# First image's prologue: repeated cell-sum and logit columns, a new order of side work on TensorE and ScalarE, and the low half of the first-layer weights moved to Pool

A Trainium2 kernel in raw Bass, reviewed for correctness before it was run.

## The reference

~~~python
import numpy as np
import jax
import jax.numpy as jnp
def _softmax(x, axis=-1):
    return jax.nn.softmax(x, axis=axis)
def _gelu(x):
    return jax.nn.gelu(x, approximate=True)
def _silu(x):
    return jax.nn.silu(x)
def _sigmoid(x):
    return jax.nn.sigmoid(x)
def _layernorm(x, axis=-1, eps=1e-05):
    m = jnp.mean(x, axis=axis, keepdims=True)
    v = jnp.var(x, axis=axis, keepdims=True)
    return (x - m) / jnp.sqrt(v + eps)
def _scatter_add(tgt, idx, src, axis=0):
    return tgt.at[idx].add(src)
def _segment_sum(src, seg, n):
    return jax.ops.segment_sum(src, seg, n)
kernel_name = 'mk_metaformer_d1_conv_nchw384_r4_bbacc4'
def setup_inputs(seed: int=0):
    np.random.seed(seed)
    _w = jnp.asarray
    def _rec_inputs():
        import jax
        import jax.numpy as jnp
        _gk = jax.random.key(seed)
        x = -0.0001372 + 0.9999 * jax.random.normal(jax.random.fold_in(_gk, 1), (4, 96, 56, 56), jnp.float32)
        return x
    x = _rec_inputs()
    def _L0_conv_setup():
        import jax, jax.numpy as jnp
        import numpy as np
        SP = 8
        def unfold3(x):
            b, c, hc, wc = x.shape
            xp = jnp.pad(x, ((0, 0), (0, 0), (1, 1), (1, 1)))
            return jnp.stack([xp[:, :, i:i + hc, j:j + wc] for i in range(3) for j in range(3)], axis=2)
        def fold3(y):
            b, _, hc, wc = y.shape
            yp = jnp.pad(y, ((0, 0), (0, 0), (1, 1), (1, 1)))
            out = jnp.zeros((b, hc, wc), y.dtype)
            for k2, (i, j) in enumerate([(i, j) for i in range(3) for j in range(3)]):
                out = out + yp[:, k2, 2 - i:2 - i + hc, 2 - j:2 - j + wc]
            return out
        def _stoken_forward(xs, qkv_w, proj_w, proj_b):
            B, C, H, W = xs.shape
            heads = 8
            hd = C // heads
            hh, ww = (H // SP, W // SP)
            n, p = (hh * ww, SP * SP)
            scale = C ** (-0.5)
            xg = xs.reshape(B, C, hh, SP, ww, SP)
            pix = xg.transpose(0, 2, 4, 3, 5, 1).reshape(B, n, p, C)
            sf = xg.mean(axis=(3, 5))
            sf9 = unfold3(sf).reshape(B, C, 9, n).transpose(0, 3, 1, 2)
            aff = jax.nn.softmax(jnp.einsum('bnpc,bnck->bnpk', pix, sf9) * scale, axis=-1)
            aff = jax.lax.stop_gradient(aff)
            aff_sum = fold3(aff.sum(2).transpose(0, 2, 1).reshape(B, 9, hh, ww))[:, None]
            sft = jnp.einsum('bnpc,bnpk->bnck', pix, aff)
            sft = fold3(sft.transpose(0, 2, 3, 1).reshape(B * C, 9, hh, ww)).reshape(B, C, hh, ww)
            sft = sft / (aff_sum + 1e-12)
            qkv = jnp.einsum('oc,bchw->bohw', qkv_w, sft).reshape(B, heads, 3 * hd, n)
            q, k, v = jnp.split(qkv, 3, axis=2)
            attn = jnp.einsum('bhdn,bhdm->bhnm', k, q) * hd ** (-0.5)
            attn = jax.nn.softmax(attn, axis=-2)
            out = jnp.einsum('bhdn,bhnm->bhdm', v, attn).reshape(B, C, hh, ww)
            out = jnp.einsum('oc,bchw->bohw', proj_w, out) + proj_b[None, :, None, None]
            sf9 = unfold3(out).reshape(B, C, 9, n).transpose(0, 3, 1, 2)
            pix_out = jnp.einsum('bnck,bnpk->bncp', sf9, aff)
            return pix_out.reshape(B, hh, ww, C, SP, SP).transpose(0, 3, 1, 4, 2, 5).reshape(B, C, H, W)
        key = jax.random.key(seed)
        ks = jax.random.split(key, 3)
        B, C, H, W = (4, 96, 56, 56)
        xs = jax.random.normal(ks[0], (B, C, H, W), jnp.float32)
        xl = jnp.zeros((1,), jnp.float32)
        qkv_w = jax.random.normal(ks[1], (3 * C, C), jnp.float32) * 0.02
        proj_w = jax.random.normal(ks[2], (C, C), jnp.float32) * 0.02
        proj_b = jnp.zeros((C,), jnp.float32)
        return {'xs': xs, 'xl': xl, 'qkv_w': qkv_w, 'proj_w': proj_w, 'proj_b': proj_b}
    _L0_conv_all = _L0_conv_setup()
    _L0_conv_in = {k: v for k, v in _L0_conv_all.items() if k in ('xl', 'qkv_w', 'proj_w', 'proj_b')}
    del _L0_conv_all
    def _L0_ffn_setup():
        import jax, jax.numpy as jnp
        import numpy as np
        NUM_EXPERTS = 4
        TOP_K = 2
        DIM = 96
        HID = 4 * DIM
        key = jax.random.key(seed)
        ks = jax.random.split(key, 5)
        B, S = (16, 512)
        scale_in = 1.0 / np.sqrt(DIM)
        scale_hid = 1.0 / np.sqrt(HID)
        return {'x': jax.random.normal(ks[0], (B, S, DIM), dtype=jnp.float32), 'gate_w': jax.random.normal(ks[1], (DIM, NUM_EXPERTS), dtype=jnp.float32) * scale_in, 'gate_b': jnp.zeros((NUM_EXPERTS,), dtype=jnp.float32), 'w1': jax.random.normal(ks[2], (NUM_EXPERTS, DIM, HID), dtype=jnp.float32) * scale_in, 'b1': jnp.zeros((NUM_EXPERTS, HID), dtype=jnp.float32), 'w2': jax.random.normal(ks[3], (NUM_EXPERTS, HID, DIM), dtype=jnp.float32) * scale_hid, 'b2': jnp.zeros((NUM_EXPERTS, DIM), dtype=jnp.float32)}
    _L0_ffn_all = _L0_ffn_setup()
    _L0_ffn_in = {k: v for k, v in _L0_ffn_all.items() if k in ('gate_w', 'gate_b', 'w1', 'b1', 'w2', 'b2')}
    del _L0_ffn_all
    return {'x': x, 'L0_conv_xl': _L0_conv_in['xl'], 'L0_conv_qkv_w': _L0_conv_in['qkv_w'], 'L0_conv_proj_w': _L0_conv_in['proj_w'], 'L0_conv_proj_b': _L0_conv_in['proj_b'], 'L0_ffn_gate_w': _L0_ffn_in['gate_w'], 'L0_ffn_gate_b': _L0_ffn_in['gate_b'], 'L0_ffn_w1': _L0_ffn_in['w1'], 'L0_ffn_b1': _L0_ffn_in['b1'], 'L0_ffn_w2': _L0_ffn_in['w2'], 'L0_ffn_b2': _L0_ffn_in['b2']}
def reference(x, L0_conv_xl, L0_conv_qkv_w, L0_conv_proj_w, L0_conv_proj_b, L0_ffn_gate_w, L0_ffn_gate_b, L0_ffn_w1, L0_ffn_b1, L0_ffn_w2, L0_ffn_b2):
    import jax
    import jax.numpy as jnp
    def _L0_conv_ref(xs, xl, qkv_w, proj_w, proj_b):
        import jax, jax.numpy as jnp
        import numpy as np
        SP = 8
        def unfold3(x):
            b, c, hc, wc = x.shape
            xp = jnp.pad(x, ((0, 0), (0, 0), (1, 1), (1, 1)))
            return jnp.stack([xp[:, :, i:i + hc, j:j + wc] for i in range(3) for j in range(3)], axis=2)
        def fold3(y):
            b, _, hc, wc = y.shape
            yp = jnp.pad(y, ((0, 0), (0, 0), (1, 1), (1, 1)))
            out = jnp.zeros((b, hc, wc), y.dtype)
            for k2, (i, j) in enumerate([(i, j) for i in range(3) for j in range(3)]):
                out = out + yp[:, k2, 2 - i:2 - i + hc, 2 - j:2 - j + wc]
            return out
        def _stoken_forward(xs, qkv_w, proj_w, proj_b):
            B, C, H, W = xs.shape
            heads = 8
            hd = C // heads
            hh, ww = (H // SP, W // SP)
            n, p = (hh * ww, SP * SP)
            scale = C ** (-0.5)
            xg = xs.reshape(B, C, hh, SP, ww, SP)
            pix = xg.transpose(0, 2, 4, 3, 5, 1).reshape(B, n, p, C)
            sf = xg.mean(axis=(3, 5))
            sf9 = unfold3(sf).reshape(B, C, 9, n).transpose(0, 3, 1, 2)
            aff = jax.nn.softmax(jnp.einsum('bnpc,bnck->bnpk', pix, sf9) * scale, axis=-1)
            aff = jax.lax.stop_gradient(aff)
            aff_sum = fold3(aff.sum(2).transpose(0, 2, 1).reshape(B, 9, hh, ww))[:, None]
            sft = jnp.einsum('bnpc,bnpk->bnck', pix, aff)
            sft = fold3(sft.transpose(0, 2, 3, 1).reshape(B * C, 9, hh, ww)).reshape(B, C, hh, ww)
            sft = sft / (aff_sum + 1e-12)
            qkv = jnp.einsum('oc,bchw->bohw', qkv_w, sft).reshape(B, heads, 3 * hd, n)
            q, k, v = jnp.split(qkv, 3, axis=2)
            attn = jnp.einsum('bhdn,bhdm->bhnm', k, q) * hd ** (-0.5)
            attn = jax.nn.softmax(attn, axis=-2)
            out = jnp.einsum('bhdn,bhnm->bhdm', v, attn).reshape(B, C, hh, ww)
            out = jnp.einsum('oc,bchw->bohw', proj_w, out) + proj_b[None, :, None, None]
            sf9 = unfold3(out).reshape(B, C, 9, n).transpose(0, 3, 1, 2)
            pix_out = jnp.einsum('bnck,bnpk->bncp', sf9, aff)
            return pix_out.reshape(B, hh, ww, C, SP, SP).transpose(0, 3, 1, 4, 2, 5).reshape(B, C, H, W)
        return _stoken_forward(xs, qkv_w, proj_w, proj_b)
    def _L0_ffn_ref(x, gate_w, gate_b, w1, b1, w2, b2):
        import jax, jax.numpy as jnp
        import numpy as np
        NUM_EXPERTS = 4
        TOP_K = 2
        DIM = 96
        HID = 4 * DIM
        scores = jnp.einsum('bsd,de->bse', x, gate_w) + gate_b
        probs = jax.nn.softmax(scores, axis=-1)
        topk_vals, topk_idx = jax.lax.top_k(probs, TOP_K)
        mask = jnp.sum(jax.nn.one_hot(topk_idx, NUM_EXPERTS, dtype=probs.dtype), axis=-2)
        masked = probs * mask
        masked = masked / (jnp.sum(masked, axis=-1, keepdims=True) + 1e-09)
        h = jax.nn.gelu(jnp.einsum('bsd,edh->ebsh', x, w1) + b1[:, None, None, :], approximate=False)
        y = jnp.einsum('ebsh,ehd->ebsd', h, w2) + b2[:, None, None, :]
        out = jnp.einsum('bse,ebsd->bsd', masked, y)
        return out
    def _gn(v, G=32, eps=1e-05):
        B_, C_, H_, W_ = v.shape
        g = v.reshape(B_, G, C_ // G, H_, W_)
        m = jnp.mean(g, axis=(2, 3, 4), keepdims=True)
        s = jnp.var(g, axis=(2, 3, 4), keepdims=True)
        return ((g - m) / jnp.sqrt(s + eps)).reshape(v.shape)
    def _ln_c(v, eps=1e-06):
        m = jnp.mean(v, axis=1, keepdims=True)
        s = jnp.var(v, axis=1, keepdims=True)
        return (v - m) / jnp.sqrt(s + eps)
    def _ln_t(v, eps=1e-05):
        m = jnp.mean(v, axis=-1, keepdims=True)
        s = jnp.var(v, axis=-1, keepdims=True)
        return (v - m) / jnp.sqrt(s + eps)
    def _to_tokens(v):
        B_, C_, H_, W_ = v.shape
        return v.reshape(B_, C_, H_ * W_).transpose(0, 2, 1)
    def _from_tokens(t, like):
        B_, C_, H_, W_ = like.shape
        return t.transpose(0, 2, 1).reshape(B_, C_, H_, W_)
    x = x + _L0_conv_ref(_ln_c(x), L0_conv_xl, L0_conv_qkv_w, L0_conv_proj_w, L0_conv_proj_b)
    t = _to_tokens(x)
    t = t + _L0_ffn_ref(_ln_t(t), L0_ffn_gate_w, L0_ffn_gate_b, L0_ffn_w1, L0_ffn_b1, L0_ffn_w2, L0_ffn_b2)
    x = _from_tokens(t, x)
    return x
_drawn_inputs = setup_inputs
def setup_inputs(seed=0):
    import zlib
    import numpy as np
    out = dict(_drawn_inputs(seed))
    spreads = {'L0_conv_proj_b': (0.0, 0.1),
     'L0_ffn_gate_b': (0.0, 0.1),
     'L0_ffn_b1': (0.0, 0.1),
     'L0_ffn_b2': (0.0, 0.1)}
    factors = {'L0_conv_qkv_w': 8.0, 'L0_conv_proj_w': 8.0}
    for name, (base, spread) in spreads.items():
        noise = np.random.default_rng([zlib.crc32(name.encode()), seed]).standard_normal(out[name].shape)
        drawn = base * np.exp(spread * noise) if base else spread * noise
        out[name] = jnp.asarray(drawn.astype(out[name].dtype))
    for name, factor in factors.items():
        out[name] = (out[name] * factor).astype(out[name].dtype)
    return out
~~~

## The kernel before

This version passed the check below.

Parts that the change does not touch are left out, as marked.

~~~python
from contextlib import ExitStack
import numpy as np
import concourse.bass as bass
from concourse import mybir
F32 = mybir.dt.float32
F16 = mybir.dt.float16
I32 = mybir.dt.int32
ALU = mybir.AluOpType
ACT = mybir.ActivationFunctionType
AX = mybir.AxisListType
B, C, H, W = 4, 96, 56, 56
SP = 8
G = H // SP
GP = G + 2
N = G * G
K9 = 3 * GP
CELL = SP * SP
PT = 2 * CELL
T = (N + 1) // 2
TR = G
PAIRS = (G + 1) // 2
TU = 4
UT = TU * PT
UNITS = (T + TU - 1) // TU
IMG = H * W
TOK = B * IMG
HEADS = 8
HD = C // HEADS
HALF = 64
ZONE = 32
GROUPS = HEADS * ZONE // 128
E = 4
HID = 4 * C
CH = HID // 128
CB = C + 1
WS = 64.0
BANK = 512
NEG = -1.0e30
AW = GP * GP + GP
CE = C + E
XC = CE + 2
NP = GP * GP
XR = C + G
NLOG = K9 + E
HALF_T = (0, 2 * TR, T)
QUARTER_T = (0, 7, 14, 20, T)
FIRST_T = (0, 2 * TU, T)
NORMAL = {3: 3, 4: 4, 8: 5, 10: 6}
FIRST_NORMAL = {3: 3, 4: 4, 9: 5, 10: 6}
LAST_NORMAL = {3: 3, 6: 4, 9: 5, 12: 6}
SLOTS = (UNITS - 1) * E + 1
RING = 5
ALL = B * SLOTS
def adds_first(b, slot):
    return b + 1 < B and (11 <= slot < (18 if b + 2 < B else SLOTS - 2) or b > 0 and slot in (1, 2))
def own_unit(b, slot):
    return (FIRST_NORMAL if b == 0 else NORMAL if b + 1 < B else LAST_NORMAL).get(slot)
def tokens_of(t):
    return min(PT, IMG - t * PT)
# ... lines 60 to 63 left out
def unit_tokens(u):
    return min(UT, IMG - u * UT)
def row_tiles(k):
    return range(k * TR, min(T, k * TR + TR))
def pieces(t):
# ... lines 69 to 80 left out
def constants():
# ... lines 82 to 86 left out
    order = np.tile(np.arange(E)[None], (128, 1))
# ... lines 88 to 92 left out
    col = np.tile(np.arange(GP), 3)
    near = np.where(np.abs(col[None] - (np.arange(G) + 1)[:, None]) <= 1, 0.0, NEG)
    near = np.tile(np.concatenate([near, np.zeros((G, E))], axis=1), (1, G))
    return (table.astype(np.float32), row.astype(np.float32), cells.astype(np.float32), near.astype(np.float32))
def build(nc, x, xtok, table, inner, cells, near, wqkv, wproj, bproj, projx, gate_w, gate_b, w1, b1, w2, b2, out):
    with ExitStack() as ctx:
        def sb(name, shape, dt=F32):
            return ctx.enter_context(nc.sbuf_tensor(name, shape, dt))
        def sem(name):
            return ctx.enter_context(nc.semaphore(name))
# ... lines 103 to 192 left out
        stage = h32[:].rearrange("p i c n -> p (i c n)")
        w1_st = stage[0:C, 0:E * HID]
        w2_st = stage[:, E * HID:E * HID + E * CH * C]
        w1_last = stage[0:C - 1, E * HID + E * CH * C:2 * E * HID + E * CH * C]
        ps = ctx.enter_context(nc.psum_tensor("ps", [128, 8, BANK], F32))
        names = """
            tab_in small_in gatew_in weights_in w1_in near_in cells_in xa_in0 xa_in1 xa_in2 xa_in3
            xb_in0 xb_in1 xb_in2 xb_in3
            xch_in b2_moved out_stored
            turned aff_turned zeros_set pool_set ident16_set gatew_done gatew_set w1_taken w1_moved w_hi weights_set
            cell_ready stats_done pixels_done shifted exp_ready scale_ready aff_ready affr_ready aff_tanh
            aff_hi aff_lo prob_tanh prob_ready so_hi so_mid norm_ready xs_ready xhi_ready xlo_third xlo_ready
            gate_shifted gate_exp gate_ready
            side_done side_act side_dve z_done hh_ready h_ready hl_ready y_done sum_done
            norm1_step norm2_step deviation_step attn_step gate_step last_unit_step""".split()
        S = {n: sem(n) for n in names}
        Y, SIDE = 6, 7
        IDLE = 2
        READER = {"SF": "act", "CEN": "act", "LOG": "dve", "SFT": "dve", "AFT": "act", "SUPT": "act", "QKV": "dve",
                  "SCO": "dve", "PRT": "act", "HEA": "dve", "HET": "act", "PRO": "dve", "PIX": "dve"}
        ROTATE = (SIDE, Y, 5, 4, 3)
        first = ([(0, "SF", k) for k in range(4)] + [(0, "CEN", 0)] + [(0, "LOG", k) for k in range(4)]
                 + [(0, "SFT", 0), (0, "AFT", 0), (0, "SUPT", 0), (0, "AFT", 1), (0, "QKV", 0), (0, "AFT", 2),
                    (0, "SCO", 0), (0, "AFT", 3), (0, "PRT", 0), (0, "HEA", 0), (0, "HET", 0), (0, "PRO", 0),
                    (0, "PRO", 1)] + [(0, "PIX", u) for u in range(UNITS)])
        then = {(0, "QKV", 0): [((1, "SF", 0), 0, 0, 2)], (0, "SCO", 0): [((1, "SF", 0), 0, 1, 2)],
                (0, "PRO", 1): [((1, "SF", 1), 1, 0, 2)], (0, "PIX", 3): [((1, "SF", 1), 1, 1, 2)],
                (0, "PIX", 4): [((1, "SF", 2), 0, 0, 1)],
                (0, "PIX", 5): [((1, "SF", 3), 1, 0, 1), ((1, "CEN", 0), 0, 0, 1)],
                (0, "PIX", 6): [((1, "LOG", 0), Y, 0, 1), ((1, "LOG", 1), SIDE, 0, 2)]}
        PIXELS = (5, 4, 3, SIDE, 5, 4, 3)
        BEFORE = []
        for n, v in enumerate(first):
            BEFORE += [(v, PIXELS[v[2]] if v[1] == "PIX" else ROTATE[n % 5], 0, 1)] + then.get(v, [])
        BETWEEN = [((1, "LOG", 1), SIDE, 1, 2)]
        EARLY = {(3, 1): (1, "SFT", 0, 0, 4), (4, 0): (1, "SFT", 0, 1, 4), (4, 1): (1, "SFT", 0, 2, 4),
                 (5, 0): (1, "SFT", 0, 3, 4), (5, 1): (1, "SUPT", 0), (6, 0): (1, "QKV", 0), (6, 1): (1, "SCO", 0),
                 (8, 1): (1, "PRT", 0), (9, 0): (1, "HEA", 0), (9, 1): (1, "HET", 0), (10, 0): (1, "PRO", 0),
                 (10, 1): (1, "PRO", 1)}
        EARLY.update({(11 + u, 1): (1, "PIX", u) for u in range(UNITS)})
        TABLE = {**EARLY, (12, 0): (2, "SF", 0), (14, 0): (2, "SF", 1), (16, 0): (2, "SF", 2), (18, 0): (2, "SF", 3),
                 (18, 1): (2, "CEN", 0), (19, 0): (2, "LOG", 0), (20, 0): (2, "LOG", 1), (21, 0): (2, "LOG", 2),
                 (22, 0): (2, "LOG", 3)}
        SHORT = EARLY
        BETWEEN_PRODUCTS = ("SF", "LOG")
# ... lines 238 to 258 left out
        bank_of = {v: bank for v, bank in visits}
        def place(v):
            return ps[:, bank_of[v], :]
        def reader_of(v):
# ... lines 263 to 273 left out
        def sum_bank(i):
            return SIDE if i == ALL - 2 else Y
        def half_tiles(k):
            return HALF_T[k], HALF_T[k + 1]
        def logit_tiles(b, k):
            return half_tiles(k) if b == 1 else (QUARTER_T[k], QUARTER_T[k + 1])
        def last_logits(b):
            return (b, "LOG", 1 if b == 1 else 3)
        def project_rows(k):
            return (range(0, 5), range(5, G))[k]
        class Steps:
            def __init__(self, engine, name):
                self.engine, self.sem, self.n = engine, S[name], 0
            def mark(self, ins):
                ins.then_inc(self.sem, 1)
                self.n += 1
            def settle(self):
                self.engine.wait_ge(self.sem, self.n)
            def link(self, ins):
# ... lines 293 to 320 left out
        def _(sp):
            def load_tokens(b):
                for part, t0, t1 in (("a", 0, T // 2), ("b", T // 2, T)):
                    sp.dma_start(xt[:, b, t0:t1, :], xtok[:, b, t0:t1, :]).then_inc(S[f"x{part}_in{b}"], 16)
            def load_channels(b):
                sp.dma_start(xch[0:C, 0:IMG], x[:, b * IMG:(b + 1) * IMG]).then_inc(S["xch_in"], 16)
            load_tokens(0)
            load_channels(0)
            load_tokens(1)
            sp.wait_ge(S["pool_set"], 2)
            sp.dma_start(aoT[C:CB, :], inner).then_inc(S["near_in"], 16)
            load_tokens(2)
            sp.wait_ge(S["side_done"], number[(0, "LOG", 3)] + 1)
            load_channels(1)
            load_tokens(3)
            sp.wait_ge(S["weights_set"], 1)
            sp.dma_start(b2_hl[1:2, :], b2_low[:]).then_inc(S["b2_moved"], 16)
            sp.wait_ge(S["w_hi"], 4)
            sp.dma_start(w1_a[C:128, :], w1_a[0:ZONE, :]).then_inc(S["w1_moved"], 16)
            sp.dma_start(w1_b[C:128, :], w1_a[ZONE:2 * ZONE, :]).then_inc(S["w1_moved"], 16)
            for c in range(CH):
                sp.dma_start(w1_c[(c + 1) * ZONE:(c + 2) * ZONE, :, :],
                             w1_a[2 * ZONE:C, :].rearrange("p (e h) -> p e h", e=E)[:, :, c * 128:(c + 1) * 128]
                             ).then_inc(S["w1_moved"], 16)
            def turn_tokens(b, u):
                sp.wait_ge(S["xhi_ready"], b * G + u + 1)
                sp.wait_ge(S["xlo_ready"], b * G + u + 1)
                n = b * UNITS + u
                if n >= RING:
                    sp.wait_ge(S["z_done"], slots_up_to(n - RING))
                sp.wait_ge(S["turned"], n * 16)
                t0, t1 = tiles(u)[0], tiles(u)[-1] + 1
                sp.dma_start(xhl[:, n % RING, 0:t1 - t0, :, :], x16[:, t0:t1, :, :], transpose=True
                             ).then_inc(S["turned"], 16)
            def turn_affinities(b):
                sp.wait_ge(S["aff_hi"], 2 * b + 2)
                sp.wait_ge(S["aff_lo"], b + 1)
                sp.wait_ge(S["side_done"], number[(b - 1, "PIX", UNITS - 1)] + 1)
                sp.dma_start(affT[:], aff16[:], transpose=True).then_inc(S["aff_turned"], 16)
            def store(b, u):
                first, n = b * IMG + u * UT, unit_tokens(u)
                sp.wait_ge(S["sum_done"], b * SLOTS + min(SLOTS, (u + 1) * E))
                sp.dma_start(out[first:first + n, :].rearrange("(t p) c -> p t c", p=min(n, PT)),
                             rows_of(b, u)[:, :, 0:C]).then_inc(S["out_stored"], 16)
            sp.wait_ge(S["pool_set"], 8)
            turn_tokens(0, 0)
            turn_tokens(0, 1)
# ... lines 368 to 385 left out
        def _(pool):
            for n, (what, value) in enumerate((
                    (ones16[:], 1.0), (aoT[:], 0.0), (vT[:], 1.0), (qm[:], 0.0), (gw[:], 0.0), (aff16[:], 0.0),
                    (x16[:, :, 2, 0:ZONE], 0.0), (xs[:, :, C - 1:C], 1.0))):
                pool.memset(what, value).then_inc(S["pool_set"], 1)
                pool.wait_ge(S["pool_set"], n + 1)
            def affinity_weights(b):
                pool.wait_ge(S["affr_ready"], 2 * b + 2)
# ... lines 394 to 413 left out
            def deviation(b):
# ... lines 415 to 424 left out
                pool.wait_ge(S["tab_in"], 16)
                pool.wait_ge(S["side_done"], number[(b - 1, "SF", 3)] + 1)
                pool.tensor_tensor(cellw[:], rstd.unsqueeze(2).to_broadcast([PT, T, 2]),
                                   onehot.unsqueeze(1).to_broadcast([PT, T, 2]), ALU.mult
                                   ).then_inc(S["cell_ready"], 1)
            def pixel_deviation(b, k):
                t0, t1 = FIRST_T[k], FIRST_T[k + 1]
                m, rstd = momp[:, :, t0:t1], rstd2[:, t0:t1]
                pool.wait_ge(S["pixels_done"], 2 * (b - 1) + k + 1)
                pool.wait_ge(S["xs_ready"], b * G if k else (b - 1) * G + 2)
                pool.wait_ge(S["gate_shifted"], b)
                ps1.mark(pool.tensor_tensor(m[:, 4, :], st2[:, t0:t1, 1], st2[:, t0:t1, 4], ALU.add))
                variance(ps1, st2[:, t0:t1, :], m, 1e-5)
                newton_begin(ps1, rstd, m[:, 3, :], seedp[:, t0:t1])
                for _ in range(3):
                    newton_step(ps1, rstd, m[:, 3, :], newtp[:, :, t0:t1])
                ps1.link(pool.tensor_tensor(m[:, 4, :], m[:, 4, :], rstd, ALU.mult))
                pool.tensor_scalar(mr[:, t0:t1], m[:, 4, :], -0.5, None, ALU.mult).then_inc(S["norm_ready"], 1)
            deviation(1)
            affinities_low(0)
            pool.wait_ge(S["w1_in"], 48)
            pool.tensor_tensor(w1_st[0:C - 1, :], w1_st[0:C - 1, :], w1_last, ALU.subtract).then_inc(S["w1_taken"], 1)
            for r in range(2):
                tokens_low(0, r)
            for b in range(B):
                for slot in range(SLOTS):
                    if b == 0 and slot == 1:
                        tokens_low(0, 2)
                        deviation(2)
                    if own_unit(b, slot - 1) is not None:
                        tokens_low(b, own_unit(b, slot - 1))
                    if b + 1 < B:
# ... lines 457 to 469 left out
        def _(act):
            for dst, src, name in (
# ... lines 472 to 474 left out
                    (wqkv_sb[:], wqkv, "small_in"), (gate_bb[:], gate_b.to_broadcast([128, E]), "small_in")):
                act.dma_start(dst, src).then_inc(S[name], 16)
            act.wait_ge(S["zeros_set"], 2)
            act.activation(scrap[:, 2:3], scrap[:, 0:1], ACT.Exp)
            act.wait_ge(S["xch_in"], 16)
            for dst, src in ((w2_st, w2), (b2_st[:], b2)):
                act.dma_start(dst, src).then_inc(S["weights_in"], 16)
            for dst, src in ((w1_st[0:C - 1, :], w1[0:C - 1, :]), (w1_st[C - 1:C, :], b1),
                             (w1_last, w1[C - 1:C, :].to_broadcast([C - 1, E * HID]))):
                act.dma_start(dst, src).then_inc(S["w1_in"], 16)
            def opened(v):
                act.wait_ge(S["side_done"], number[v] + 1)
                return place(v)
            def split_second_weights():
                act.wait_ge(S["weights_in"], 32)
                act.activation(w2_hi[:].rearrange("p a c -> p (a c)"), w2_st, ACT.Copy, scale=WS
                               ).then_inc(S["w_hi"], 1)
                act.activation(b2_hl[0:1, :], b2_st[:], ACT.Copy, scale=WS).then_inc(S["w_hi"], 1)
            def split_first_weights():
                act.wait_ge(S["w1_taken"], 1)
                act.activation(w1_a[0:C, :], w1_st, ACT.Copy, scale=WS).then_inc(S["w_hi"], 1)
            def scale_weights():
                act.activation(w2_f[:].rearrange("p a c -> p (a c)"), w2_st, ACT.Copy, scale=WS
                               ).then_inc(S["w_hi"], 1)
            def cells_summed(b, k):
                bank = opened((b, "SF", k))
                rows = slice(1 + 2 * k, 1 + min(G, 2 * k + 2))
# ... lines 502 to 520 left out
            def affinities_high(b):
                act.wait_ge(S["aff_ready"], 2 * b + 2)
                if b > 0:
                    if b == 1:
                        act.wait_ge(S["side_done"], number[(0, "AFT", 3)] + 1)
                    else:
                        act.wait_ge(S["aff_turned"], (b - 1) * 16)
                else:
                    act.wait_ge(S["pool_set"], 6)
                for zone in (0, 2):
                    act.copy(aff16[:, :, zone * ZONE:zone * ZONE + K9], affn[:]).then_inc(S["aff_hi"], 1)
            def affinities_turned(b, k):
                bank = opened((b, "AFT", k))
                first = row_tiles(k)[0] * PT
                n = min(IMG - first, TR * PT)
                act.copy(affT[0:3 * ZONE, :, :].rearrange("k t p -> k (t p)")[:, first:first + n],
                         bank[0:3 * ZONE, 0:n // 2].bitcast(F16)
                         ).then_inc(S["side_act"], 1)
            def super_turned(b):
                bank = opened((b, "SUPT", 0))
                act.copy(sfn[:].rearrange("p (i j) -> p i j", j=G), bank[0:C, 0:NP].rearrange("p (i j) -> p i j", j=GP)[
                    :, 1:G + 1, 1:G + 1]).then_inc(S["side_act"], 1)
            def attention_tanh(b):
                act.wait_ge(S["side_dve"], reads_up_to((b, "SCO", 0)))
                act.activation(prob[:], prob[:], ACT.Tanh, scale=0.5 * float(HD) ** -0.5).then_inc(S["prob_tanh"], 1)
                act.wait_ge(S["prob_tanh"], 2 * b - 1)
                act.activation(pden[:], prob[:], ACT.Copy, bias=1.0, scale=-1.0).then_inc(S["prob_tanh"], 1)
            def first_attention():
                act.wait_ge(S["side_dve"], reads_up_to((0, "SCO", 0)))
                act.activation(prob[:], prob[:], ACT.Exp, scale=float(HD) ** -0.5).then_inc(S["prob_ready"], 1)
            def probabilities_turned(b):
                bank = opened((b, "PRT", 0))
                act.copy(probT[:].rearrange("n h m -> n (h m)"), bank[0:N, :]).then_inc(S["side_act"], 1)
# ... lines 554 to 568 left out
            def tokens_high(b, r):
                act.wait_ge(S["xs_ready"], b * G + r + 1)
                if b > 0:
                    act.wait_ge(S["xlo_ready"], (b - 1) * G + r + 1)
                    act.wait_ge(S["turned"], ((b - 1) * UNITS + r + 1) * 16)
                else:
                    act.wait_ge(S["pool_set"], 8)
                rows = slice(tiles(r)[0], tiles(r)[-1] + 1)
                act.copy(x16[:, rows, 0:2, 0:C], xs[:, rows, :].unsqueeze(2).to_broadcast([PT, len(tiles(r)), 2, C])
# ... lines 578 to 583 left out
            def side_read(v):
# ... lines 585 to 593 left out
                elif kind == "PRT":
                    probabilities_turned(b)
                elif kind == "HET":
                    heads_turned(b)
                elif kind == "PRO":
                    projected(b, k)
            def hidden_full(i):
                z = ps[:, CH * (i % 2):CH * (i % 2) + CH, 0:width(i)]
                act.wait_ge(S["z_done"], i + 1)
                if i < 3:
                    act.wait_ge(S["weights_set"], 3)
                    act.wait_ge(S["w_hi"], 4)
                elif whole(i - 3):
                    act.wait_ge(S["y_done"], i - 2)
                else:
                    act.wait_ge(S["hl_ready"], halved(i - 3))
                act.activation(h32[:, i % 3, :, 0:width(i)], z, ACT.Gelu, scale=1.0 / WS).then_inc(S["h_ready"], 1)
            def hidden_high(i):
                if whole(i):
                    return
# ... lines 614 to 616 left out
                act.copy(hh[:, i % 3, :, 0:width(i)], h32[:, i % 3, :, 0:width(i)]).then_inc(S["hh_ready"], 1)
            for k in range(4):
                cells_summed(0, k)
            cells_centred(0)
            affinity_exponentials(0, 0)
            split_second_weights()
            affinity_exponentials(0, 1)
            affinities_high(0)
            scale_weights()
            affinities_turned(0, 0)
            super_turned(0)
            affinities_turned(0, 1)
            split_first_weights()
            affinities_turned(0, 2)
            first_attention()
            cells_summed(1, 0)
            affinities_turned(0, 3)
            probabilities_turned(0)
            heads_turned(0)
            for k in range(2):
                projected(0, k)
                projected_again(0, k)
            for k in range(1, 4):
                cells_summed(1, k)
            cells_centred(1)
            tokens_high(0, 0)
            tokens_high(0, 1)
            gate_exponentials(0)
            affinity_exponentials(1, 0)
            act.activation(scrap[:, 5:6], scrap[:, 0:1], ACT.Gelu)
            hidden_full(0)
            hidden_high(0)
# ... lines 649 to 682 left out
        def _(dve):
# ... lines 684 to 689 left out
            def per_token(v, n):
                return v.unsqueeze(2).to_broadcast([PT, v.shape[1], n])
            def statistics(b, t0, t1):
                if b > 1:
                    dve.wait_ge(S["cell_ready"], b)
# ... lines 695 to 718 left out
            def logits(b, k):
# ... lines 720 to 725 left out
                n1.mark(dve.tensor_tensor(aff[:, t0:t1, :], z[:, :, 0:K9], per_token(rc[:, b, t0:t1], K9), ALU.mult))
                dve.tensor_copy(xt[:, b, t0:t1, C:CE], z[:, :, K9:NLOG]).then_inc(S["side_dve"], 1)
            def affinity_shift(k):
                t0, t1 = half_tiles(k)
# ... lines 730 to 751 left out
            def affinities_scaled(b):
                dve.wait_ge(S["scale_ready"], 2 * b + 2)
                dve.wait_ge(S["side_done"], number[(b - 1, "SFT", 0)] + 1)
                scale_affinities(dve, 0, PAIRS).then_inc(S["affr_ready"], 2)
            def first_weights(k):
# ... lines 757 to 794 left out
            def projected(b, k):
# ... lines 796 to 799 left out
                dve.tensor_tensor(so[2 * ZONE:3 * ZONE, units, :],
                                  bank[0:ZONE, 0:len(rows) * CE].rearrange("p (n c) -> p n c", c=CE),
                                  so[0:ZONE, units, :], ALU.subtract).then_inc(S["side_dve"], 1)
            def add_pixels(b, r):
                bank = opened((b, "PIX", r))
# ... lines 805 to 808 left out
            def pixel_statistics(b, r):
                dve.wait_ge(S["side_dve"], reads_up_to((b, "PIX", r)))
                if b > 0 and r == 0:
                    dve.wait_ge(S["norm_ready"], 2 * b)
# ... lines 813 to 829 left out
            def normalise(b, r):
                dve.wait_ge(S["norm_ready"], 2 * b + (1 if r < 2 else 2))
                if b > 0:
                    dve.wait_ge(S["xhi_ready"], (b - 1) * G + r + 1)
# ... lines 834 to 840 left out
            def gate_logits(b):
# ... lines 842 to 847 left out
                gt.link(dve.tensor_reduce(gs[:, 0, :], g, AX.X, ALU.max))
                dve.tensor_tensor(g, g, over_experts(gs[:, 0, :]), ALU.subtract).then_inc(S["gate_shifted"], 1)
            def gate_ranks(b):
                g = gl[:, b % 2, :, :]
# ... lines 852 to 865 left out
            def gate_weights(b):
                g = gl[:, b % 2, :, :]
                gt.settle()
                gt.link(dve.scalar_tensor_tensor(out=g, in0=ga[:], scalar=1.5, in1=ge[:], op0=ALU.is_lt, op1=ALU.mult))
                gt.link(dve.tensor_reduce(gs[:, 2, :], g, AX.X, ALU.add))
                gt.link(dve.scalar_tensor_tensor(out=gs[:, 2, :], in0=gs[:, 1, :], scalar=1e-9, in1=gs[:, 2, :],
                                                 op0=ALU.mult, op1=ALU.add))
                gt.link(dve.reciprocal(gs[:, 2, :], gs[:, 2, :]))
                dve.scalar_tensor_tensor(out=g, in0=g, scalar=1.0 / WS, in1=over_experts(gs[:, 2, :]), op0=ALU.mult,
                                         op1=ALU.mult).then_inc(S["gate_ready"], 1)
            def split_weights(which):
                dve.wait_ge(S["w_hi"], 2 if which[0] else 4)
                split = ((w1_a[0:C, :], w1_b[0:C, :], w1_st), (b2_hl[0:1, :], b2_low[:], b2_st[:]),
                         (w2_hi[:].rearrange("p a c -> p (a c)"), w2_lo[:].rearrange("p a c -> p (a c)"), w2_st))
                for n in which:
                    hi, lo, src = split[n]
                    dve.scalar_tensor_tensor(out=lo, in0=src, scalar=WS, in1=hi, op0=ALU.mult, op1=ALU.subtract
                                             ).then_inc(S["weights_set"], 1)
            def side_read(v):
                b, kind, k = v
                if kind == "LOG":
                    logits(b, k)
                elif kind == "SFT":
                    super_normalised(b)
                elif kind == "QKV":
                    queries(b)
                elif kind == "SCO":
# ... lines 893 to 909 left out
            def add_expert(i):
# ... lines 911 to 925 left out
                    if all_experts(i) and j < TU - 1:
                        last_unit.link(ins)
                ins.then_inc(S["sum_done"], 1)
            for n, what in enumerate((scrap[:], sg[:], b2_hl[:], affr[:], xch[:, IMG:])):
                dve.memset(what, 0.0).then_inc(S["zeros_set"], 1)
            dve.wait_ge(S["zeros_set"], 5)
            statistics(0, 0, T // 2)
            statistics(0, T // 2, T)
            first_deviation()
            for k in range(4):
                statistics(1, row_tiles(k)[0], row_tiles(k)[-1] + 1)
            dve.tensor_copy(ident16[:], ident).then_inc(S["ident16_set"], 1)
            dve.wait_ge(S["gatew_done"], 1)
            dve.tensor_copy(gate_c[:], ps[0:C, 0, 0:E]).then_inc(S["gatew_set"], 1)
            dve.wait_ge(S["gatew_set"], 1)
            dve.tensor_copy(sfw[0:C, :, K9:NLOG], gate_c[:].unsqueeze(1).to_broadcast([C, G, E])
                            ).then_inc(S["gatew_set"], 1)
            dve.wait_ge(S["gatew_done"], 2)
            dve.wait_ge(S["small_in"], 64)
            dve.tensor_copy(wproj_sb[:, C:CE], ps[0:CB, 1, 0:E]).then_inc(S["gatew_set"], 1)
            dve.tensor_copy(gd[:, :, :, 3], order.unsqueeze(1).to_broadcast([PT, T, E]))
            logits(0, 0)
            logits(0, 1)
            affinity_shift(0)
            logits(0, 2)
            affinity_sums(0, 0)
            affinities_scaled_first(0)
            logits(0, 3)
            affinity_shift(1)
            first_weights(0)
            affinity_sums(0, 1)
            affinities_scaled_first(1)
            first_weights(1)
            split_weights((1, 2))
            super_normalised(0)
            dve.wait_ge(S["pool_set"], 4)
            statistics(2, 0, 6)
            queries(0)
            statistics(2, 6, 12)
            shift_scores(0)
            statistics(2, 12, T)
            finish_heads(0)
            split_weights((0,))
            projected(0, 0)
            projected(0, 1)
            for r in range(G):
                add_pixels(0, r)
                pixel_statistics(0, r)
                if r == 1:
                    first_pixel_deviation(0)
                    normalise(0, 0)
                    normalise(0, 1)
# ... lines 978 to 1044 left out
        def _(pe):
# ... lines 1046 to 1052 left out
            def sum_cells(b, k, part, parts):
                v = (b, "SF", k)
                if part == 0:
                    if k == 0:
                        pe.wait_ge(S["cell_ready"], b + 1)
                    bank(v)
                for j in share(len(row_tiles(k)), part, parts):
                    t = row_tiles(k)[j]
                    n = tokens_of(t)
                    ins = pe.matmul(place(v)[0:C, 2 * j:2 * j + 2], xt[0:n, b, t, 0:C], cellw[0:n, t, :], start=True,
                                    stop=True)
                if part == parts - 1:
                    ins.then_inc(S["side_done"], 1)
            def centre_cells(b):
                pe.wait_ge(S["side_act"], reads_up_to((b, "SF", 3)))
                o = bank((b, "CEN", 0))
                pe.matmul(o[0:C, 0:NP], centring, sg[:], start=True, stop=True).then_inc(S["side_done"], 1)
            def logits(b, k, part, parts):
                t0, t1 = logit_tiles(b, k)
                v = (b, "LOG", k)
                if part == 0:
                    if k == 0:
                        pe.wait_ge(S["side_act"], reads_up_to((b, "CEN", 0)))
                        pe.wait_ge(S["xch_in"], 16 * (b + 1))
                    bank(v)
                for t in [t0 + j for j in share(t1 - t0, part, parts)]:
                    for p0, p1, r in pieces(t):
                        ins = pe.matmul(place(v)[p0:p1, (t - t0) * NLOG:(t - t0 + 1) * NLOG], xch[:, t * PT + p0:t * PT + p1],
                                        sfw[:, r, :], start=True, stop=True)
                if part == parts - 1:
                    ins.then_inc(S["side_done"], 1)
            def sum_super(b, part, parts):
                v = (b, "SFT", 0)
                if part == 0:
                    bank(v)
                for t in share(T, part, parts):
                    if t in HALF_T:
                        pe.wait_ge(S["affr_ready"], 2 * b + HALF_T.index(t) + 1)
# ... lines 1091 to 1104 left out
            def turn_super_back(b):
                pe.wait_ge(S["side_dve"], reads_up_to((b, "SFT", 0)))
                o = bank((b, "SUPT", 0))
                pe.transpose(o[0:C, 0:NP], sftT[:], ident[0:NP, 0:NP]).then_inc(S["side_done"], 1)
            def queries(b):
                pe.wait_ge(S["side_act"], reads_up_to((b, "SUPT", 0)))
                o = bank((b, "QKV", 0))
                for n in range(2 * GROUPS):
                    pe.matmul(o[:, n * N:(n + 1) * N], wqkv_sb[:, n * 128:(n + 1) * 128], sfn[:], start=True,
                              stop=True)
                pe.matmul(o[0:N, 2 * GROUPS * N:2 * GROUPS * N + C], sfn[:], wqkv_sb[:, 2 * HEADS * ZONE:],
                          start=True, stop=True).then_inc(S["side_done"], 1)
            def scores(b):
                pe.wait_ge(S["side_dve"], reads_up_to((b, "QKV", 0)))
                o = bank((b, "SCO", 0))
                for g in range(GROUPS):
# ... lines 1121 to 1130 left out
            def heads(b):
                pe.wait_ge(S["side_act"], reads_up_to((b, "PRT", 0)))
                o = bank((b, "HEA", 0))
                for h in range(HEADS):
# ... lines 1135 to 1138 left out
            def turn_heads(b):
                pe.wait_ge(S["side_dve"], reads_up_to((b, "HEA", 0)))
                o = bank((b, "HET", 0))
                pe.transpose(o[0:C, 0:N], ao[:], ident[0:N, 0:N]).then_inc(S["side_done"], 1)
            def project(b, k):
                if k == 0:
                    pe.wait_ge(S["side_act"], reads_up_to((b, "HET", 0)))
                o = bank((b, "PRO", k))
                for n, r in enumerate(project_rows(k)):
# ... lines 1148 to 1150 left out
            def pixels(b, r):
                if b == 0:
                    pe.wait_ge(S["side_act"], reads_up_to((0, "AFT", tiles(r)[-1] // TR)))
                else:
                    pe.wait_ge(S["aff_turned"], b * 16)
                k = int(pieces(tiles(r)[-1])[-1][2] in project_rows(1))
                pe.wait_ge(S["so_mid"], 2 * b + k + 1)
                pe.wait_ge(S["side_dve"], reads_up_to((b, "PRO", k)))
                o = bank((b, "PIX", r))
                for j, t in enumerate(tiles(r)):
# ... lines 1161 to 1193 left out
            def second_bias(i):
# ... lines 1195 to 1202 left out
                elif i > 0:
                    pe.wait_ge(S["sum_done"], i if sum_bank(i - 1) == Y else i - 1)
                pe.matmul(y, ones16[0:ZONE, :], bias, start=True, stop=False, skip_group_check=True)
            def first_layer(i, between=None):
                b, slot = divmod(i, SLOTS)
                r, e = divmod(slot, E)
                full = 2 * CH * (width(i) // unit_tokens(r))
                if e == 0:
                    pe.wait_ge(S["turned"], (b * UNITS + r + 1) * 16)
                if i >= 2:
                    pe.wait_ge(S["h_ready"], i - 1)
# ... lines 1214 to 1228 left out
            def second_layer(i):
# ... lines 1230 to 1254 left out
                ins.then_inc(S["y_done"], 1)
            def keep_busy(n):
                for _ in range(n):
                    pe.matmul(ps[:, IDLE, 0:TU * C], ones16[:], ones16[:, 0:C].unsqueeze(1).to_broadcast([128, TU, C]),
                              start=True, stop=True)
            pe.wait_ge(S["pool_set"], 1)
            keep_busy(62)
            pe.wait_ge(S["tab_in"], 16)
            pe.wait_ge(S["gatew_in"], 32)
            pe.matmul(ps[0:C, 0, 0:E], centring, gate_st[:], start=True, stop=True).then_inc(S["gatew_done"], 1)
            pe.wait_ge(S["zeros_set"], 5)
            for v, _, part, parts in BEFORE:
                if v == (0, "LOG", 0):
                    pe.wait_ge(S["gatew_set"], 1)
                    pe.matmul(ps[0:CB, 1, 0:E], projx_sb[:], gate_c[:], start=True, stop=True
                              ).then_inc(S["gatew_done"], 1)
                    pe.wait_ge(S["gatew_set"], 2)
                    pe.wait_ge(S["cells_in"], 32)
                    pe.wait_ge(S["ident16_set"], 1)
                if v == (0, "QKV", 0):
                    pe.wait_ge(S["near_in"], 16)
                    pe.wait_ge(S["small_in"], 64)
                    pe.wait_ge(S["gatew_set"], 3)
                    pe.wait_ge(S["pool_set"], 4)
                if v == (1, "LOG", 1):
                    pe.wait_ge(S["weights_set"], 3)
                    pe.wait_ge(S["w_hi"], 4)
                    pe.wait_ge(S["b2_moved"], 16)
                    pe.wait_ge(S["w1_moved"], 5 * 16)
                    for where in (0, 1):
                        pe.wait_ge(S[reader_of(last_before_slots(where))], reads_up_to(last_before_slots(where)))
                    first_layer(0)
                side(v, part, parts)
                if v[1] in ("SUPT", "PRT", "HEA", "HET"):
                    keep_busy(3)
            for where in (3, 4, 5):
                pe.wait_ge(S[reader_of(last_before_slots(where))], reads_up_to(last_before_slots(where)))
            first_layer(1)
            for v, _, part, parts in BETWEEN:
                side(v, part, parts)
            pe.wait_ge(S[reader_of(last_before_slots(Y))], reads_up_to(last_before_slots(Y)))
            for i in range(ALL):
                b, slot = divmod(i, SLOTS)
                v = side_at(b, slot, 0)
# ... lines 1299 to 1309 left out
def kernel(x, L0_conv_xl, L0_conv_qkv_w, L0_conv_proj_w, L0_conv_proj_b, L0_ffn_gate_w, L0_ffn_gate_b, L0_ffn_w1,
# ... lines 1311 to 1342 left out
    args = [nc.dram_tensor(n, a.shape, mybir.dt.from_np(a.dtype), kind="ExternalInput").ap()
            for n, a in arrays.items()]
    out = nc.dram_tensor("out", [TOK, C], F32, kind="ExternalOutput").ap()
# ... lines 1346 to 1349 left out
~~~

## The change

The change shortens the prologue before the expert slots. TensorE is kept busy by widening the small cell-sum and logit matmuls with repeated columns that later tiles overwrite, in place of some dummy matmuls. The super-token chain now runs ahead of the affinity transposes, and image 1's cell sums fill the gaps around the head steps. The residual of the first-layer weights moves from VectorE to Pool under a new semaphore, and the projection is split into rows 0–2 and 3–6 so that the first pixel units can start sooner.

~~~diff
--- before.py
+++ after.py
@@ -44,8 +44,9 @@
 NLOG = K9 + E
 HALF_T = (0, 2 * TR, T)
 QUARTER_T = (0, 7, 14, 20, T)
 FIRST_T = (0, 2 * TU, T)
+CELL_COPIES, LOGIT_COPIES = 40, 4
 NORMAL = {3: 3, 4: 4, 8: 5, 10: 6}
 FIRST_NORMAL = {3: 3, 4: 4, 9: 5, 10: 6}
 LAST_NORMAL = {3: 3, 6: 4, 9: 5, 12: 6}
 SLOTS = (UNITS - 1) * E + 1
@@ -198,9 +199,9 @@
         names = """
             tab_in small_in gatew_in weights_in w1_in near_in cells_in xa_in0 xa_in1 xa_in2 xa_in3
             xb_in0 xb_in1 xb_in2 xb_in3
             xch_in b2_moved out_stored
-            turned aff_turned zeros_set pool_set ident16_set gatew_done gatew_set w1_taken w1_moved w_hi weights_set
+            turned aff_turned zeros_set pool_set ident16_set gatew_done gatew_set w1_taken w1_low w1_moved w_hi weights_set
             cell_ready stats_done pixels_done shifted exp_ready scale_ready aff_ready affr_ready aff_tanh
             aff_hi aff_lo prob_tanh prob_ready so_hi so_mid norm_ready xs_ready xhi_ready xlo_third xlo_ready
             gate_shifted gate_exp gate_ready
             side_done side_act side_dve z_done hh_ready h_ready hl_ready y_done sum_done
@@ -211,15 +212,15 @@
         READER = {"SF": "act", "CEN": "act", "LOG": "dve", "SFT": "dve", "AFT": "act", "SUPT": "act", "QKV": "dve",
                   "SCO": "dve", "PRT": "act", "HEA": "dve", "HET": "act", "PRO": "dve", "PIX": "dve"}
         ROTATE = (SIDE, Y, 5, 4, 3)
         first = ([(0, "SF", k) for k in range(4)] + [(0, "CEN", 0)] + [(0, "LOG", k) for k in range(4)]
-                 + [(0, "SFT", 0), (0, "AFT", 0), (0, "SUPT", 0), (0, "AFT", 1), (0, "QKV", 0), (0, "AFT", 2),
-                    (0, "SCO", 0), (0, "AFT", 3), (0, "PRT", 0), (0, "HEA", 0), (0, "HET", 0), (0, "PRO", 0),
+                 + [(0, "SFT", 0), (0, "SUPT", 0), (0, "AFT", 0), (0, "QKV", 0), (0, "AFT", 1), (0, "SCO", 0),
+                    (0, "AFT", 2), (0, "PRT", 0), (0, "AFT", 3), (0, "HEA", 0), (0, "HET", 0), (0, "PRO", 0),
                     (0, "PRO", 1)] + [(0, "PIX", u) for u in range(UNITS)])
         then = {(0, "QKV", 0): [((1, "SF", 0), 0, 0, 2)], (0, "SCO", 0): [((1, "SF", 0), 0, 1, 2)],
-                (0, "PRO", 1): [((1, "SF", 1), 1, 0, 2)], (0, "PIX", 3): [((1, "SF", 1), 1, 1, 2)],
-                (0, "PIX", 4): [((1, "SF", 2), 0, 0, 1)],
-                (0, "PIX", 5): [((1, "SF", 3), 1, 0, 1), ((1, "CEN", 0), 0, 0, 1)],
+                (0, "HEA", 0): [((1, "SF", 1), 1, 0, 2)], (0, "HET", 0): [((1, "SF", 1), 1, 1, 2)],
+                (0, "PRO", 1): [((1, "SF", 2), 0, 0, 2)], (0, "PIX", 2): [((1, "SF", 2), 0, 1, 2)],
+                (0, "PIX", 3): [((1, "SF", 3), 1, 0, 1)], (0, "PIX", 4): [((1, "CEN", 0), 0, 0, 1)],
                 (0, "PIX", 6): [((1, "LOG", 0), Y, 0, 1), ((1, "LOG", 1), SIDE, 0, 2)]}
         PIXELS = (5, 4, 3, SIDE, 5, 4, 3)
         BEFORE = []
         for n, v in enumerate(first):
@@ -279,9 +280,9 @@
             return half_tiles(k) if b == 1 else (QUARTER_T[k], QUARTER_T[k + 1])
         def last_logits(b):
             return (b, "LOG", 1 if b == 1 else 3)
         def project_rows(k):
-            return (range(0, 5), range(5, G))[k]
+            return (range(0, 3), range(3, G))[k]
         class Steps:
             def __init__(self, engine, name):
                 self.engine, self.sem, self.n = engine, S[name], 0
             def mark(self, ins):
@@ -443,8 +444,13 @@
             deviation(1)
             affinities_low(0)
             pool.wait_ge(S["w1_in"], 48)
             pool.tensor_tensor(w1_st[0:C - 1, :], w1_st[0:C - 1, :], w1_last, ALU.subtract).then_inc(S["w1_taken"], 1)
+            pool.wait_ge(S["w_hi"], 4)
+            pool.wait_ge(S["w1_taken"], 1)
+            pool.tensor_scalar(w1_st, w1_st, WS, None, ALU.mult).then_inc(S["w1_taken"], 1)
+            pool.wait_ge(S["w1_taken"], 2)
+            pool.tensor_tensor(w1_b[0:C, :], w1_st, w1_a[0:C, :], ALU.subtract).then_inc(S["w1_low"], 1)
             for r in range(2):
                 tokens_low(0, r)
             for b in range(B):
                 for slot in range(SLOTS):
@@ -600,9 +606,10 @@
             def hidden_full(i):
                 z = ps[:, CH * (i % 2):CH * (i % 2) + CH, 0:width(i)]
                 act.wait_ge(S["z_done"], i + 1)
                 if i < 3:
-                    act.wait_ge(S["weights_set"], 3)
+                    act.wait_ge(S["weights_set"], 2)
+                    act.wait_ge(S["w1_low"], 1)
                     act.wait_ge(S["w_hi"], 4)
                 elif whole(i - 3):
                     act.wait_ge(S["y_done"], i - 2)
                 else:
@@ -622,22 +629,23 @@
             split_second_weights()
             affinity_exponentials(0, 1)
             affinities_high(0)
             scale_weights()
+            super_turned(0)
             affinities_turned(0, 0)
-            super_turned(0)
             affinities_turned(0, 1)
-            split_first_weights()
-            affinities_turned(0, 2)
             first_attention()
             cells_summed(1, 0)
+            affinities_turned(0, 2)
+            probabilities_turned(0)
             affinities_turned(0, 3)
-            probabilities_turned(0)
+            cells_summed(1, 1)
             heads_turned(0)
+            split_first_weights()
             for k in range(2):
                 projected(0, k)
                 projected_again(0, k)
-            for k in range(1, 4):
+            for k in range(2, 4):
                 cells_summed(1, k)
             cells_centred(1)
             tokens_high(0, 0)
             tokens_high(0, 1)
@@ -872,14 +880,12 @@
                                                  op0=ALU.mult, op1=ALU.add))
                 gt.link(dve.reciprocal(gs[:, 2, :], gs[:, 2, :]))
                 dve.scalar_tensor_tensor(out=g, in0=g, scalar=1.0 / WS, in1=over_experts(gs[:, 2, :]), op0=ALU.mult,
                                          op1=ALU.mult).then_inc(S["gate_ready"], 1)
-            def split_weights(which):
-                dve.wait_ge(S["w_hi"], 2 if which[0] else 4)
-                split = ((w1_a[0:C, :], w1_b[0:C, :], w1_st), (b2_hl[0:1, :], b2_low[:], b2_st[:]),
-                         (w2_hi[:].rearrange("p a c -> p (a c)"), w2_lo[:].rearrange("p a c -> p (a c)"), w2_st))
-                for n in which:
-                    hi, lo, src = split[n]
+            def split_weights():
+                dve.wait_ge(S["w_hi"], 2)
+                for hi, lo, src in ((b2_hl[0:1, :], b2_low[:], b2_st[:]),
+                                    (w2_hi[:].rearrange("p a c -> p (a c)"), w2_lo[:].rearrange("p a c -> p (a c)"), w2_st)):
                     dve.scalar_tensor_tensor(out=lo, in0=src, scalar=WS, in1=hi, op0=ALU.mult, op1=ALU.subtract
                                              ).then_inc(S["weights_set"], 1)
             def side_read(v):
                 b, kind, k = v
@@ -931,16 +937,16 @@
             dve.wait_ge(S["zeros_set"], 5)
             statistics(0, 0, T // 2)
             statistics(0, T // 2, T)
             first_deviation()
-            for k in range(4):
-                statistics(1, row_tiles(k)[0], row_tiles(k)[-1] + 1)
             dve.tensor_copy(ident16[:], ident).then_inc(S["ident16_set"], 1)
             dve.wait_ge(S["gatew_done"], 1)
             dve.tensor_copy(gate_c[:], ps[0:C, 0, 0:E]).then_inc(S["gatew_set"], 1)
             dve.wait_ge(S["gatew_set"], 1)
             dve.tensor_copy(sfw[0:C, :, K9:NLOG], gate_c[:].unsqueeze(1).to_broadcast([C, G, E])
                             ).then_inc(S["gatew_set"], 1)
+            for k in range(4):
+                statistics(1, row_tiles(k)[0], row_tiles(k)[-1] + 1)
             dve.wait_ge(S["gatew_done"], 2)
             dve.wait_ge(S["small_in"], 64)
             dve.tensor_copy(wproj_sb[:, C:CE], ps[0:CB, 1, 0:E]).then_inc(S["gatew_set"], 1)
             dve.tensor_copy(gd[:, :, :, 3], order.unsqueeze(1).to_broadcast([PT, T, E]))
@@ -955,18 +961,17 @@
             first_weights(0)
             affinity_sums(0, 1)
             affinities_scaled_first(1)
             first_weights(1)
-            split_weights((1, 2))
+            split_weights()
             super_normalised(0)
             dve.wait_ge(S["pool_set"], 4)
             statistics(2, 0, 6)
             queries(0)
             statistics(2, 6, 12)
             shift_scores(0)
             statistics(2, 12, T)
             finish_heads(0)
-            split_weights((0,))
             projected(0, 0)
             projected(0, 1)
             for r in range(G):
                 add_pixels(0, r)
@@ -1058,10 +1063,12 @@
                     bank(v)
                 for j in share(len(row_tiles(k)), part, parts):
                     t = row_tiles(k)[j]
                     n = tokens_of(t)
-                    ins = pe.matmul(place(v)[0:C, 2 * j:2 * j + 2], xt[0:n, b, t, 0:C], cellw[0:n, t, :], start=True,
-                                    stop=True)
+                    copies = CELL_COPIES if b < 2 else 1
+                    ins = pe.matmul(place(v)[0:C, 2 * j:2 * j + 2 * copies].rearrange("p (r c) -> p r c", c=2),
+                                    xt[0:n, b, t, 0:C], cellw[0:n, t, :].unsqueeze(1).to_broadcast([n, copies, 2]),
+                                    start=True, stop=True, skip_group_check=True)
                 if part == parts - 1:
                     ins.then_inc(S["side_done"], 1)
             def centre_cells(b):
                 pe.wait_ge(S["side_act"], reads_up_to((b, "SF", 3)))
@@ -1076,10 +1083,14 @@
                         pe.wait_ge(S["xch_in"], 16 * (b + 1))
                     bank(v)
                 for t in [t0 + j for j in share(t1 - t0, part, parts)]:
                     for p0, p1, r in pieces(t):
-                        ins = pe.matmul(place(v)[p0:p1, (t - t0) * NLOG:(t - t0 + 1) * NLOG], xch[:, t * PT + p0:t * PT + p1],
-                                        sfw[:, r, :], start=True, stop=True)
+                        at = (t - t0) * NLOG
+                        copies = min(LOGIT_COPIES, (BANK - at) // NLOG) if b < 2 else 1
+                        ins = pe.matmul(place(v)[p0:p1, at:at + copies * NLOG].rearrange("p (r n) -> p r n", n=NLOG),
+                                        xch[:, t * PT + p0:t * PT + p1],
+                                        sfw[:, r, :].unsqueeze(1).to_broadcast([XR, copies, NLOG]), start=True, stop=True,
+                                        skip_group_check=True)
                 if part == parts - 1:
                     ins.then_inc(S["side_done"], 1)
             def sum_super(b, part, parts):
                 v = (b, "SFT", 0)
@@ -1276,18 +1287,17 @@
                     pe.wait_ge(S["small_in"], 64)
                     pe.wait_ge(S["gatew_set"], 3)
                     pe.wait_ge(S["pool_set"], 4)
                 if v == (1, "LOG", 1):
-                    pe.wait_ge(S["weights_set"], 3)
+                    pe.wait_ge(S["weights_set"], 2)
+                    pe.wait_ge(S["w1_low"], 1)
                     pe.wait_ge(S["w_hi"], 4)
                     pe.wait_ge(S["b2_moved"], 16)
                     pe.wait_ge(S["w1_moved"], 5 * 16)
                     for where in (0, 1):
                         pe.wait_ge(S[reader_of(last_before_slots(where))], reads_up_to(last_before_slots(where)))
                     first_layer(0)
                 side(v, part, parts)
-                if v[1] in ("SUPT", "PRT", "HEA", "HET"):
-                    keep_busy(3)
             for where in (3, 4, 5):
                 pe.wait_ge(S[reader_of(last_before_slots(where))], reads_up_to(last_before_slots(where)))
             first_layer(1)
             for v, _, part, parts in BETWEEN:
~~~

## The check

The check is the build for the chip, then a run in the instruction-level simulator with its race detector on. The run must end, and the outputs must be finite and agree with the reference within bounds. The ways it can end:

A. it passes
B. a data race: two accesses to the same memory (SBUF, PSUM or DRAM) that nothing orders, a PSUM bank conflict among them
C. a semaphore race: a wait that different increments can meet, or an increment or clear that is not ordered with a wait and can change what the wait sees
D. deadlock or hang: instructions wait on each other for ever, whether the build finds the cycle, the simulator stops, or the run times out
E. NaN or inf turns up in an output or on the way
F. wrong values: finite, but they differ from the reference by more than the check allows
G. a read of memory that was never written or still holds another tile's data, or an access out of bounds
H. the build refuses the kernel: no space, an operand or instruction that the hardware rules do not allow, or a check of the builder such as low-precision accumulation
I. the chip stops the program with an error

## The review, before the run

**Repeated columns.** `sum_cells` writes columns 2j to 2j+80, at most 92 of 512. Each later tile rewrites its own columns with `start=True`. This needs ascending j across parts. `sum_super` waits only at t = 0 and t = 14, so `share` must be contiguous and ascending. For logits, the widest case is image 1 with at = 13·31 = 403 and (512−403)//31 = 3 copies, ending at 496. Readers open the bank only after the last part. Safe. The zero-step operand has the same form as in `keep_busy`.

**Weights.** `w_hi` counts 2 (second weights), 3 (`scale_weights`) and 4 (`split_first_weights`). Pool waits for 4 before it scales `w1_st` in place, so ScalarE's read is finished. It then waits `w1_taken` 2 and raises `w1_low`. `first_layer(0)` and the first three `hidden_full` calls, which overwrite the staging in `h32`, wait on `w1_low`, `weights_set` 2 and `w_hi` 4. The b2 split is still first, so SP's `weights_set` 1 still means `b2_low`. WS = 64 is exact, so the values match the old ones.

**Projection rows.** Four rows of 100 columns fit a bank. Units 0 and 1 end in rows 1 and 2, so k = 0; from unit 2 on k = 1. Safe.

**Statistics(1) move.** Of other engines' increments, VectorE waits there only for `gatew_done` 1, which TensorE gives early. No cycle.

**Deadlock.** Pool now stalls until `w_hi` 4. `split_first_weights` itself waits only for `w1_taken` 1 for that, and Pool has given it already. No cycle found.

**Side visits.** `side_done` rises only at a visit's last part, so `number` and `reads_up_to` must follow last-part order. The old code confirms this: (1,SF,0) had its parts after QKV and SCO, with AFT2 between them, and ScalarE read it after AFT2. `side_act` is a plain count, so ScalarE must read in exactly that order.

TensorE's new order is SUPT, AFT0, QKV, (1,SF,0) part 0, AFT1, SCO, (1,SF,0) part 1, AFT2, PRT, AFT3, HEA, (1,SF,1) part 0, **HET, (1,SF,1) part 1**, PRO0. The ScalarE visits count as follows:

- SF 1–4, CEN 5, SUPT 6, AFT0 7, AFT1 8
- (1,SF,0) 9, AFT2 10, PRT 11, AFT3 12
- HET 13, (1,SF,1) 14

ScalarE's program is `affinities_turned(0, 3)`, `cells_summed(1, 1)`, `heads_turned(0)`. Its 13th increment therefore comes from `cells_summed(1, 1)`, and `heads_turned` gives the 14th. This does not hang, because TensorE issues HET and the second SF part without needing either read.

`project(0, 0)` waits with `pe.wait_ge(S["side_act"], reads_up_to((0, "HET", 0)))`, which is 13. That is met when the cell sums are copied, before `heads_turned` has written the turned heads into `aoT`. The bank wait for PRO0 concerns bank 7, last read for AFT2 at count 10, so it adds nothing. TensorE then reads `aoT` for the projection while ScalarE's copy into it is still to come or in flight, and nothing orders the two. The matmuls could also take the zeros from Pool's `memset`, giving wrong values for image 0, but a race detector should report the access pair first.

Bank 3, which holds HET, is reused at PIX2. By then `so_mid` follows ScalarE's later `projected` work, so that reuse is ordered. From count 14 on the totals agree again. The analogous (1,SF,0) pair is consistent: completed after SCO, read after AFT1 and before AFT2.

**Least trust:** the order of `cells_summed(1, 1)` and `heads_turned(0)` against `then[(0, "HET", 0)]`. The bodies of `reads_up_to` and `heads_turned` are not shown, so some doubt remains. A wait-side semaphore fault is unlikely, since one engine makes all `side_act` increments in order.

A 13%, B 73%, C 3%, D 3%, E 1%, F 4%, G 1%, H 2%, I 0%.

Forecast: B

## The result

The version failed with a data race.

~~~text
RaceCondition: Single-core race (core 0)
READ(aoT) without proper synchronization with prior op WRITE(aoT) which is Activation instruction #39, but this READ is only synchronized with Activation instructions through #38.
Prior Instruction I-943 : ACT TensorCopy wait:S[side_done]>=21 out=[dt.float32@aoT_set+10:[[90, 96], [9, 7], [1, 7]]] in=[dt.float32@ps_set+1536:[[4096, 96], [1, 49]]]  update:S[side_act]++1
Current Instruction I-4006 :  PE Matmult wait:S[side_act]>=10 out=[dt.float32@ps_set+3584:[[4096, 32], [1, 100]]] in=[dt.float32@wproj_sb_set:[[100, 97], [1, 100]], dt.float32@aoT_set:[[90, 97], [1, 32]]] start_tensor_calc=True stop_tensor_calc=True tile_size=(128, 32) tile_position=(0, 0) 
~~~

## The repair

A later version passed the same check. Against the failing version:

~~~diff
--- before.py
+++ after.py
@@ -632,20 +632,20 @@
             scale_weights()
             super_turned(0)
             affinities_turned(0, 0)
             affinities_turned(0, 1)
             first_attention()
             cells_summed(1, 0)
             affinities_turned(0, 2)
             probabilities_turned(0)
             affinities_turned(0, 3)
+            heads_turned(0)
             cells_summed(1, 1)
-            heads_turned(0)
             split_first_weights()
             for k in range(2):
                 projected(0, k)
                 projected_again(0, k)
             for k in range(2, 4):
                 cells_summed(1, k)
             cells_centred(1)
             tokens_high(0, 0)
             tokens_high(0, 1)
~~~

## Why

**Fault.** TensorE and ScalarE disagree on the order of two side visits, and `side_act` is a count that cannot tell them apart.

The change puts the second part of image 1's second cell sum directly behind the head transpose: `(0, "HET", 0): [((1, "SF", 1), 1, 1, 2)]`. A visit raises `side_done` at its last part, so TensorE finishes HET first and (1,SF,1) next. Counting from zero along `BEFORE`, HET is visit 20 and (1,SF,1) is visit 21. The message confirms the first: the ScalarE copy of HET carries `wait:S[side_done]>=21`, which is 20 + 1.

ScalarE's program has the reverse order:

```
affinities_turned(0, 3)
cells_summed(1, 1)
heads_turned(0)
```

**Arithmetic.** Count one `side_act` increment per ScalarE visit, in TensorE's order. SF gives 1–4, CEN 5, SUPT 6, AFT0 7, AFT1 8, (1,SF,0) 9, AFT2 10, PRT 11, AFT3 12, HET 13 and (1,SF,1) 14. `project(0, 0)` therefore waits for 13 in `pe.wait_ge(S["side_act"], reads_up_to((b, "HET", 0)))`. In ScalarE's program the 13th increment comes from `cells_summed(1, 1)`, and `heads_turned` gives the 14th.

1. TensorE issues HET and then (1,SF,1). It needs neither read to go on.
2. ScalarE waits for (1,SF,1), copies it and raises `side_act` to 13.
3. TensorE passes its wait and starts the first projection matmul, which reads `aoT`.
4. ScalarE's copy from bank 3 into `aoT` need not have finished, or even begun, by then, and nothing orders the two.

**The message.** The write is `ps_set+1536`, which is bank 3, into `aoT_set+10`, the inner 7×7 of the padded grid. HET is entry 19 of `first`, and `ROTATE[19 % 5]` is 3. The matmul writes `ps_set+3584`, bank 7, where PRO 0 belongs (entry 20). It reads columns 0–31 of `aoT`, and the first three of the write's seven rows cover 10–16, 19–25 and 28–34, so the two overlap.

The printed `side_act>=10` is the bank wait: AFT2 used bank 7 last, at count 10. That wait alone would not reach the instruction before the copy. "Only synchronized with Activation instructions through #38" therefore fits the earlier wait for 13, met by the instruction just ahead of #39.

**Repair.** It moves one line, so that `heads_turned(0)` runs before `cells_summed(1, 1)`. ScalarE now reads in the order in which TensorE finishes. The 13th increment is the one on the copy into `aoT`, and the unchanged wait means what it says. This is a cure: no wait was added or relaxed, and the fault was the order itself.

The repeated columns, the move of the first-layer residual to Pool with `w1_low`, the new split of `project_rows`, the move of image 1's `statistics` and the removed `keep_busy(3)` stay as they were. They had no part in this failure.

**Not settled.** The value 13 is counted from the printed schedule, since `reads_up_to` and `heads_turned` are not printed. The failing run stopped at the race, so it does not show whether its output values would have been wrong.

## On a chip

It could do harm on a chip: the projection could read `aoT` before or during ScalarE's copy and take the zeros of Pool's `memset`, giving finite wrong values for image 0 that vary with timing. This rests on the code and on the Trainium skill's page "Trainium Architecture — The Big Picture", which says that engines run in parallel and are ordered only by semaphores. No chip run is shown.

## The review in hindsight

The review named the race, the buffer and the pair of accesses, and chose the right letter. The deciding step was to write both engines' orders side by side with running counts: "Its 13th increment therefore comes from `cells_summed(1, 1)`, and `heads_turned` gives the 14th." It then asked what the 13th increment lets through, and found the projection's read of `aoT`.

It also worked out that the bank wait "concerns bank 7, last read for AFT2 at count 10, so it adds nothing". That is the `side_act>=10` printed on the matmul. It ruled out a hang for a stated reason, that TensorE issues both visits without needing either read. It did rely on unprinted bodies for the counts, and it said so; the message's banks and `side_done` value agree with them.

## What to carry to other kernels

When one counting semaphore stands for a list of different events, the engine that increments it must go through them in the order in which the waits were numbered. After any reordering of a schedule, write the two engines' orders in columns with running counts, and for each wait name the instruction that gives its last increment. In this kernel a visit split in parts takes its place by its last part, so moving that part past another visit's end renumbers it. Two neighbours swapped on one side need not hang: the totals agree again afterwards, and any wait on the count between them can be met too early.
